# A change to a kernel

A Trainium2 kernel in raw Bass. Each change is traced through the code before it is run; then its result is given, and at the end why.

## The inputs

From the reference program:

~~~python
kernel_name = 'mk_adj_preln_d4_adj_256_c9c8c5'
~~~

The reference program's inputs, by name, type and shape:

~~~text
x: float32 [32, 512, 256]
adj: int32 [32, 512, 512]
L0_gnn_W: float32 [256, 256]
L0_gnn_a: float32 [512]
L1_gnn_Wq: float32 [256, 256]
L1_gnn_bq: float32 [256]
L1_gnn_Wk: float32 [256, 256]
L1_gnn_bk: float32 [256]
L1_gnn_Wv: float32 [256, 256]
L1_gnn_bv: float32 [256]
L1_gnn_Wo: float32 [256, 256]
L1_gnn_bo: float32 [256]
L2_gnn_a0: float32 [256]
L2_gnn_a1: float32 [256]
L2_gnn_a2: float32 [256]
L2_gnn_a3: float32 [256]
L3_gnn_W: float32 [256, 256]
L3_gnn_a: float32 [1, 512]
~~~

## The kernel

This version passes the check below. Parts that the changes do not touch are left out, as marked.

~~~python
from contextlib import ExitStack
import concourse.bass as bass
from concourse import mybir
P = 128
F32 = mybir.dt.float32
F16 = mybir.dt.float16
BF16 = mybir.dt.bfloat16
I16 = mybir.dt.int16
I32 = mybir.dt.int32
ALU = mybir.AluOpType
ACT = mybir.ActivationFunctionType
AX = mybir.AxisListType.X
MAX = bass.bass_isa.ReduceOp.max
EPS = 1e-5
SLOPE = 0.2
EDGE_FILL = -9e15
MASKED = -1e30
LOWEST = -3e38
EDGE_TYPES = 4
H = 8
GROUPS = 2
FRONT, BACK, TAIL = 0, 1, 2
ORDER = [
# ... lines 24 to 44 left out
class Signal:
    def __init__(self, nc, ctx, name, per_graph):
        self.sem = ctx.enter_context(nc.semaphore(name))
        self.per_graph = per_graph
    def wait(self, engine, graph, k):
        engine.wait_ge(self.sem, graph * self.per_graph + k)
    def wait_second(self, engine, graph, k, sem, value):
        second_wait(engine, sem, value, self.sem, graph * self.per_graph + k)
def second_wait(engine, sem, value, graph_sem, graph_value):
    if not isinstance(graph_value, int):
        graph_value = engine.to_reg(graph_value)
    engine.wait_ge(sem, value)
    engine.wait_ge(graph_sem, graph_value)
class Bank:
    def __init__(self, nc, ctx, index, tensor):
        self.tensor = tensor
        self.filled = ctx.enter_context(nc.semaphore(f"bank{index}_filled"))
        self.emptied = ctx.enter_context(nc.semaphore(f"bank{index}_emptied"))
        self.fills = [0] * len(PARTS)
FIRST, SECOND, LOOP, BEFORE_LAST, LAST = range(5)
PARTS = ((FRONT,), (FRONT, BACK), (FRONT, BACK, TAIL), (BACK, TAIL), (TAIL,))
class Pass:
    def __init__(self, part, front, back, tail, turn=0):
        self.part, self.front, self.back, self.tail, self.turn = part, front, back, tail, turn
        self.graph = None
    def steps(self):
        for stage, name, arg in ORDER:
            if stage in PARTS[self.part]:
                self.graph = (self.front, self.back, self.tail)[stage]
                yield name, arg
def gnn_stack_kernel(nc, x, adj, W0, a0_vec, Wq, bq, Wk, bk, Wv, bv, Wo, bo,
                     e0, e1, e2, e3, W3, a3_vec, out):
    B, N, D = x.shape
    HD = D // H
    NT = N // P
    DC = D // P
    HPG = P // HD
    assert HPG * GROUPS == H and B > 2
    QK_SCALE = float(HD) ** -0.5
    PROJECTIONS = 2 * GROUPS
    SPLIT_ROWS = 3 * HD
    ATTEND = GROUPS * NT
# ... lines 87 to 89 left out
    with ExitStack() as ctx:
        def sb(name, shape, dt):
            return ctx.enter_context(nc.sbuf_tensor(name, shape, dt))
        def sem(name):
            return ctx.enter_context(nc.semaphore(name))
        def signal(name, per_graph=1):
            return Signal(nc, ctx, name, per_graph)
        x_new = sb("x_new", [P, NT, D], F32)
        xs = [sb(f"xs{i}", [P, NT, D], F32) for i in range(2)]
        hs = [sb(f"hs{i}", [P, NT, D], F32) for i in range(2)]
        hT = [sb(f"hT{i}", [P, DC, N], F32) for i in range(2)]
        wh = [sb(f"wh{i}", [P, NT, D + 1], F32) for i in range(2)]
        adjc = [sb(f"adjc{i}", [P, NT, N], BF16) for i in range(2)]
        adjT = [sb(f"adjT{i}", [P, NT, N], BF16) for i in range(2)]
        mask = [sb(f"mask{i}", [P, NT, N], BF16) for i in range(2)]
        z_lo = [sb(f"z_lo{i}", [P, N], F32) for i in range(2)]
        z_hi = [sb(f"z_hi{i}", [P, N], F32) for i in range(2)]
        attend_probs = sb("attend_probs", [P, 2, HPG, N], F32)
        back_probs = sb("back_probs", [P, NT, N], F32)
        front_probs = sb("front_probs", [P, NT, N], F32)
        gat_pT = [front_probs, back_probs]
# ... lines 111 to 113 left out
        elu_pos = sb("elu_pos", [P, NT, D], F32)
        elu_exp = sb("elu_exp", [P, NT, D], F32)
        qs_tiles = sb("qs", [P, H * NT, P], F16)
        qs = qs_tiles[:, :, :].rearrange("p (h t) n -> p h (t n)", t=NT)
        ks = sb("ks", [P, H, N], F16)
        hi = sb("hi", [P, PROJECTIONS, N], F16)
        lo = sb("lo", [P, PROJECTIONS, N], F16)
        rowmax = sb("rowmax", [P, H * NT], F32)
        shift_rows = sb("shift_rows", [HPG * NT, GROUPS, P], F16)
        heads = sb("heads", [P, GROUPS, N], F32)
        rden = sb("rden", [P, N], F32)
        edge = sb("edge", [P, NT, N], F32)
        ha = sb("ha", [P, 2, DC, N], F32)
        result = sb("result", [P, NT, D], F32)
        w0 = sb("w0", [P, DC, D], F32)
        wqT = sb("wqT", [P, DC, D], F32)
        wkT = sb("wkT", [P, DC, D], F32)
        wvT = sb("wvT", [P, DC, D], F32)
        woT = sb("woT", [P, DC, D], F32)
        w3T = sb("w3T", [P, DC, D], F32)
        f_rep = sb("f_rep", [P, 2, DC, P], F32)
        f_col = sb("f_col", [P, 2, DC], F32)
        src_bc = sb("src_bc", [P, 2, D], F32)
        dst_bc = sb("dst_bc", [P, 2, D], F32)
        bv_bc = sb("bv_bc", [P, D], F32)
        bo_bc = sb("bo_bc", [P, D], F32)
        qk_bias = sb("qk_bias", [P, PROJECTIONS], F32)
        edge_a = sb("edge_a", [P, EDGE_TYPES, DC], F32)
        parts = nc.dram_tensor("head_parts", (GROUPS, 2, 2, P, N), F16, kind="Internal").ap()
        ident = sb("ident", [P, P], F32)
        identb = sb("identb", [P, P], BF16)
        ones = sb("ones", [P, P], F32)
        minus_one = sb("minus_one", [P, 1], F32)
        minus_half = sb("minus_half", [P, NT], F32)
        stats = sb("stats", [P, 2, NT, 6], F32)
        mv = sb("mv", [P, 2, NT, 2], F32)
        veps = sb("veps", [P, 2, NT], F32)
        negm = sb("negm", [P, 2, NT], F32)
        rstd = sb("rstd", [P, 2, NT], F32)
        norm_bias = sb("norm_bias", [P, 2, NT], F32)
        g = sb("g", [P, 2, NT], F32)
        gm = sb("gm", [P, 2, 1], F32)
        gmax = sb("gmax", [P, 2, 1], F32)
        ngmax = sb("ngmax", [P, 2, 2], F32)
        bcol = sb("bcol", [P, 2, NT], F32)
        dcol = sb("dcol", [P, 2, NT], F32)
        rcp = sb("rcp", [P, 2, NT], F32)
        edge_max = sb("edge_max", [P, NT], F32)
        edge_neg = sb("edge_neg", [P, NT], F32)
        over_one = sb("over_one", [P, 1], F32)
# ... lines 164 to 167 left out
        banks = [Bank(nc, ctx, i, ctx.enter_context(nc.psum_tensor(f"bank{i}", [P, N], F32)))
                 for i in range(8)]
        RINGS = {"front": (0, 1, 2), "mixed": (3,), "dens": (4,), "back": (5, 6, 7)}
        def half_head(arg):
            head, half = divmod(arg, 2)
            return [(head, t) for t in (2 * half, 2 * half + 1)]
        def fills(name, arg):
            if name == "turn":
                for k in range(DC):
                    yield "front" if arg < 2 else "back", ("hT", arg, k)
            if name == "project":
                ring = "front" if arg == 0 else "back"
                for j in range(NT // 2):
                    yield ring, ("wh", arg, j)
                yield ring, ("f", arg)
            if name == "adjacency":
                for j in range(NT // 2):
                    yield "front", ("adj", j)
            if name == "gather":
                l, t = divmod(arg, NT)
                yield "front" if l == 0 else "back", ("gat", l, t)
            if name in ("qk", "v"):
                yield "front", (name, arg)
            if name == "rowmax":
# ... lines 192 to 211 left out
        place, used = {}, {name: 0 for name in RINGS}
        for part in range(len(PARTS)):
# ... lines 214 to 220 left out
        def fills_before(now, key):
            bank, nth = place[now.part, key]
            nth += sum(bank.fills[part] for part in range(now.part) if part != LOOP)
            return nth if now.part < LOOP else now.turn * bank.fills[LOOP] + nth
        def await_empty(pe, now, key):
            bank = place[now.part, key][0]
            pe.wait_ge(bank.emptied, fills_before(now, key) + 1)
            return bank.tensor
        def await_filled(engine, now, key):
            bank = place[now.part, key][0]
            engine.wait_ge(bank.filled, fills_before(now, key) + 1)
            return bank.tensor
        def await_chain_and_filled(engine, now, key, links):
            bank = place[now.part, key][0]
            second_wait(engine, dve_chain, links, bank.filled, fills_before(now, key) + 1)
            return bank.tensor
        def await_read(engine, now, keys):
            last = {place[now.part, key][0]: key for key in keys}
            for bank, key in last.items():
                engine.wait_ge(bank.emptied, fills_before(now, key) + 2)
        def filled(now, key):
            return place[now.part, key][0].filled
        def emptied(now, key):
            return place[now.part, key][0].emptied
        def hT_keys(l):
            return [("hT", l, k) for k in range(DC)]
        def rest_bank(n):
            return banks[RINGS["back"][n % len(RINGS["back"])]]
        def types_beyond_one(engine, now):
            more_types_ready.wait_second(engine, now.back, 1, consts_made, POOL_CONSTS)
            return engine.value_load(more_types[0:1, 0:1], min_val=0, max_val=EDGE_TYPES * NT * N)
        def layer_input(l):
            return x_new if l == 0 else xs[l // 2]
        def half_of(l):
            return l // 2
        consts_in = sem("consts_in")
        consts_made = sem("consts_made")
        consts_chain = sem("consts_chain")
        setup_filled = sem("setup_filled")
        setup_emptied = sem("setup_emptied")
# ... lines 261 to 273 left out
        gm_ready = {l: signal(f"gm_ready{l}") for l in (0, 3)}
# ... lines 275 to 282 left out
        STACK_DMAS = 2 * 3
# ... lines 284 to 299 left out
        CONST_DMAS = 5 + 1 + 4 + 2 + 2 * GROUPS + EDGE_TYPES * DC
        POOL_CONSTS = 3 + 2 + 2 + 3
        def raw_weight(k):
            whole = (attend_probs[:, 0], attend_probs[:, 1], edge[:, :, :])[k // 2]
            return whole[:, 2 * (k % 2)].rearrange("p (c d) -> p c d", c=DC)
        def run(engine, one_pass):
            one_pass(Pass(FIRST, 0, None, None))
            one_pass(Pass(SECOND, 1, 0, None))
            with engine.Fori(0, B - 2) as turn:
                one_pass(Pass(LOOP, turn + 2, turn + 1, turn, turn))
            one_pass(Pass(BEFORE_LAST, None, B - 1, B - 2, B - 2))
            one_pass(Pass(LAST, None, None, B - 1, B - 2))
        block = ctx.enter_context(nc.Block())
        @block.sync
        def _(sp):
            def const(dst, src):
                sp.dma_start(dst, src).then_inc(consts_in, 16)
            def row(v, first, size):
                return v[first:first + size].rearrange("(o d) -> o d", o=1).partition_broadcast(P).squeeze(1)
            for k, w in enumerate((Wq, Wk, Wv, Wo, W3)):
                const(raw_weight(k), w.rearrange("(c p) d -> p c d", p=P))
            const(w0[:, :, :], W0.rearrange("(c p) e -> p c e", p=P))
            const(src_bc[:, 0], row(a0_vec, 0, D))
            const(dst_bc[:, 0], row(a0_vec, D, D))
            const(src_bc[:, 1], row(a3_vec, 0, D))
            const(dst_bc[:, 1], row(a3_vec, D, D))
            const(bv_bc[:, :], row(bv, 0, D))
            const(bo_bc[:, :], row(bo, 0, D))
            for f, b in enumerate((bq, bk)):
                for gr in range(GROUPS):
                    const(qk_bias[:, 2 * gr + f:2 * gr + f + 1],
# ... lines 331 to 334 left out
            def one_pass(now):
                if now.front is not None:
                    if now.part != FIRST:
                        x_used.wait(sp, now.back, 1)
                    sp.dma_start(x_new[:, :, :], x_nodes[now.front]).then_inc(x_in.sem, 16)
                    if now.part != FIRST:
                        adj_ready.wait(sp, now.back, 1)
                    sp.dma_start(adj_in[:, :, :], adj_rows[now.front]).then_inc(adj_landed.sem, 16)
                for name, arg in now.steps():
                    if name == "stack":
                        gr, group = arg, slice(2 * arg, 2 * arg + 2)
                        await_read(sp, now, [("qk", 2 * gr + 1)])
                        for part, halves in enumerate((hi, lo)):
                            sp.dma_start(parts[gr, part].rearrange("f p n -> p f n"),
                                         halves[:, group]).then_inc(parted[gr].sem, 16)
                        parted[gr].wait(sp, now.front, 2 * 16)
                        for keys, stack in enumerate((qs, ks)):
                            for quarter, part in enumerate(((0, 1, 0), (0, 0, 1))[keys]):
# ... lines 353 to 355 left out
                    if name == "shift":
                        await_read(sp, now, [("shift", arg)])
                        sp.dma_start(qs_tiles[SPLIT_ROWS:SPLIT_ROWS + 1, arg * HPG * NT:(arg + 1) * HPG * NT],
                                     shift_rows[:, arg]).then_inc(shift_in[arg].sem, 16)
# ... lines 360 to 362 left out
        def _(pool):
            links = 0
            nc.gpsimd.memset(ident[:, :], 0.0).then_inc(consts_chain, 1)
            nc.gpsimd.memset(identb[:, :], 0.0).then_inc(consts_chain, 1)
            pool.wait_ge(consts_chain, 2)
            for m in (ident, identb):
                nc.gpsimd.affine_select(out=m[:, :], in_=m[:, :], compare_op=ALU.not_equal, fill=1.0, base=0,
                                        pattern=[[-1, P]], channel_multiplier=1).then_inc(consts_made, 1)
            nc.gpsimd.memset(ones[:, :], 1.0).then_inc(consts_made, 1)
            nc.gpsimd.memset(minus_one[:, :], -1.0).then_inc(consts_made, 1)
            nc.gpsimd.memset(minus_half[:, :], -0.5).then_inc(consts_made, 1)
            for w in wh:
                nc.gpsimd.memset(w[:, :, D:D + 1], 1.0).then_inc(consts_made, 1)
            pool.wait_ge(consts_made, POOL_CONSTS - 3)
            nc.gpsimd.memset(ks[SPLIT_ROWS:P], 0.0).then_inc(consts_made, 1)
            nc.gpsimd.memset(qs_tiles[SPLIT_ROWS:P], 0.0).then_inc(consts_made, 1)
            pool.wait_ge(consts_made, POOL_CONSTS - 1)
            nc.gpsimd.memset(ks[SPLIT_ROWS:SPLIT_ROWS + 1], 1.0).then_inc(consts_made, 1)
            pool.wait_ge(consts_made, POOL_CONSTS)
            pool.sem_inc(adj_used.sem, 1)
            pool.sem_inc(stored.sem, 1)
            pool.wait_ge(setup_done, 2)
            def one_pass(now):
# ... lines 386 to 388 left out
                for name, arg in now.steps():
                    if name == "relu":
                        i, graph = half_of(arg), now.graph
                        var_ready[arg].wait(pool, graph, 1)
                        nc.gpsimd.tensor_tensor(rstd[:, i], veps[:, i], minus_half[:, :], ALU.pow).then_inc(pool_chain, 1)
                        links += 1
                        pool.wait_ge(pool_chain, links)
                        nc.gpsimd.tensor_tensor(norm_bias[:, i], negm[:, i], rstd[:, i],
                                                ALU.mult).then_inc(norm_ready[arg].sem, 1)
                    if name == "convert":
                        adj_landed.wait_second(pool, now.front, 16, consts_chain, 2)
                        adj_used.wait_second(pool, now.front, 1, consts_chain, 2)
                        nc.gpsimd.tensor_scalar(adjc[0][:, :, :].rearrange("p t n -> p (t n)"),
                                                adj_in[:, :, :].rearrange("p t n -> p (t n)"),
# ... lines 403 to 408 left out
                    if name == "edge_clear":
                        h_ready[2].wait_second(pool, now.back, 1, consts_chain, 2)
                        nc.gpsimd.memset(edge[:, :, :], EDGE_FILL).then_inc(edge_cleared.sem, 1)
                    if name == "count_types":
                        over_one_ready.wait_second(pool, now.back, 1, consts_chain, 2)
                        nc.gpsimd.partition_all_reduce(over_one_max[:, :], over_one[:, :], P, MAX).then_inc(pool_chain, 1)
                        links += 1
                        pool.wait_ge(pool_chain, links)
                        nc.gpsimd.tensor_copy(more_types[:, :], over_one_max[:, :]).then_inc(more_types_ready.sem, 1)
                    if name == "target":
                        i, graph = half_of(arg), now.graph
                        gm_ready[arg].wait_second(pool, graph, 1, consts_chain, 2)
                        nc.gpsimd.partition_all_reduce(gmax[:, i], gm[:, i], P, MAX).then_inc(gmax_ready[arg].sem, 1)
            run(pool, one_pass)
        @block.scalar
        def _(act):
            act.wait_ge(consts_in, CONST_DMAS * 16)
            nc.scalar.mul(qk_bias[:, 0::2], qk_bias[:, 0::2], QK_SCALE).then_inc(setup_done, 1)
            act.wait_ge(setup_done, 2)
            def copy_out(now, key, dst, src=lambda bank: bank[:, :]):
                bank = await_filled(act, now, key)
                nc.scalar.copy(dst, src(bank)).then_inc(emptied(now, key), 1)
            def scale_features(c):
                for k in range(DC):
                    last = nc.scalar.activation(ha[:, c % 2, k], hT[1][:, k], ACT.Copy, scale=edge_a[:, c, k:k + 1])
                return last
            def weigh(now, l):
                i, graph = half_of(l), now.graph
                z_ready[l].wait(act, graph, 1)
                nc.scalar.activation(bcol[:, i], g[:, i], ACT.Exp, bias=ngmax[:, i, 0:1])
                nc.scalar.activation(dcol[:, i], g[:, i], ACT.Exp, bias=ngmax[:, i, 1:2], scale=SLOPE)
                nc.scalar.activation(z_hi[i][:, :], z_hi[i][:, :], ACT.Exp, scale=SLOPE - 1.0)
                nc.scalar.activation(z_lo[i][:, :], z_lo[i][:, :], ACT.Exp, scale=1.0 - SLOPE).then_inc(rows_ready[l].sem, 1)
                rows_ready[l].wait(act, graph, 1)
                for j in range(NT):
                    nc.scalar.activation(gat_pT[i][:, j], z_lo[i][:, :], ACT.Copy,
                                         scale=bcol[:, i, j:j + 1]).then_inc(outer_ready[l].sem, 1)
            def one_pass(now):
                for name, arg in now.steps():
                    if name == "relu":
                        i, graph = half_of(arg), now.graph
                        norm_ready[arg].wait(act, graph, 1)
                        x = layer_input(arg)
                        for t in range(NT):
                            last = nc.scalar.activation(hs[i][:, t], x[:, t], ACT.Relu, bias=norm_bias[:, i, t:t + 1],
                                                        scale=rstd[:, i, t:t + 1])
                        last.then_inc(h_ready[arg].sem, 1)
                    if name == "turn":
                        copy_out(now, ("hT", arg, 1), hT[half_of(arg)][:, 1])
                    if name == "project":
                        for j in range(NT // 2):
                            copy_out(now, ("wh", arg, j), wh[half_of(arg)][:, 2 * j:2 * j + 2, 0:D],
                                     lambda bank: bank[:, :].rearrange("p (a d) -> p a d", a=2))
                    if name == "adjacency":
                        if now.part != FIRST:
                            adjT_used.wait(act, now.back, 1)
                        for j in range(NT // 2):
                            copy_out(now, ("adj", j), adjT[0][:, 2 * j:2 * j + 2],
                                     lambda bank: bank[:, :].bitcast(BF16).rearrange("p (a n) -> p a n", a=2))
                    if name == "weigh":
                        weigh(now, arg)
                    if name == "elu":
                        await_read(act, now, [("gat", 0, t) for t in range(NT)])
                        nc.scalar.activation(elu_exp[:, :, :], elu_exp[:, :, :], ACT.Exp).then_inc(elu_out.sem, 1)
                    if name == "qk":
                        bank = await_filled(act, now, ("qk", arg))
                        nc.scalar.activation(hi[:, arg], bank[:, :], ACT.Identity,
                                             bias=qk_bias[:, arg:arg + 1]).then_inc(hi_ready.sem, 1)
                    if name == "shift":
                        key = ("shift", arg)
                        bank = await_filled(act, now, key)
                        nc.scalar.mul(shift_rows[:, arg], bank[0:HPG * NT, 0:P], -1.0).then_inc(emptied(now, key), 1)
                    if name == "attend":
                        for hh in range(HPG):
                            key = ("turned", arg, hh)
                            bank = await_filled(act, now, key)
                            nc.scalar.activation(attend_probs[:, arg % 2, hh], bank[:, :],
                                                 ACT.Exp).then_inc(emptied(now, key), 1)
                    if name == "count_types":
                        adj_used.wait(act, now.back, 1 + 1)
                        nc.scalar.activation(ha[:, 1].rearrange("p c n -> p (c n)").bitcast(BF16)[:, 0:NT * N],
                                             adjc[1][:, :, :].rearrange("p t n -> p (t n)"), ACT.Relu, bias=minus_one[:, :],
# ... lines 491 to 505 left out
                    if name == "edge_exp":
                        edge_ready.wait(act, now.back, 1)
                        for t in range(NT):
                            last = nc.scalar.activation(edge[:, t], edge[:, t], ACT.Exp, bias=edge_neg[:, t:t + 1],
# ... lines 510 to 516 left out
        def _(dve):
            links = 0
            def link(instruction):
                nonlocal links
                links += 1
                instruction.then_inc(dve_chain, 1)
                dve.wait_ge(dve_chain, links)
            dve.wait_ge(consts_in, CONST_DMAS * 16)
            dve.wait_ge(consts_made, POOL_CONSTS)
            for k, dst in enumerate((wqT, wkT, wvT, woT, w3T)):
                for c in range(DC):
                    n = k * DC + c
                    dve.wait_ge(setup_filled, n + 1)
                    nc.vector.tensor_scalar(dst[:, c], banks[n % 2].tensor[:, 0:D], QK_SCALE if dst is wqT else 1.0,
                                            None, ALU.mult).then_inc(setup_emptied, 1)
            dve.wait_ge(setup_emptied, 5 * DC)
            for gi, w in enumerate((w0, w3T)):
                for c in range(DC):
                    last = nc.vector.tensor_tensor_reduce(out=elu_pos[:, gi * DC + c], in0=w[:, c], in1=src_bc[:, gi],
                                                          scale=1.0, scalar=0.0, op0=ALU.mult, op1=ALU.add,
                                                          accum_out=f_col[:, gi, c:c + 1])
            link(last)
            for gi in range(2):
                for c in range(DC):
                    last = nc.vector.tensor_scalar(f_rep[:, gi, c], ones[:, :], f_col[:, gi, c:c + 1], None, ALU.mult)
            last.then_inc(setup_done, 1)
            def statistics(now, l):
                i = half_of(l)
                for t in range(NT):
                    last = nc.vector.bn_stats(stats[:, i, t], layer_input(l)[:, t])
                link(last)
                for t in range(NT):
                    last = nc.vector.bn_aggr(mv[:, i, t], stats[:, i, t])
                link(last)
                nc.vector.tensor_scalar(negm[:, i], mv[:, i, :, 0], -1.0, None, ALU.mult)
                nc.vector.tensor_scalar(veps[:, i], mv[:, i, :, 1], EPS, None, ALU.add).then_inc(var_ready[l].sem, 1)
            def target_terms(now, l):
                i = half_of(l)
                await_read(dve, now, [("wh", l, j) for j in range(NT // 2)])
                for t in range(NT):
                    last = nc.vector.tensor_tensor_reduce(out=gat_pT[i][:, t, 0:D], in0=wh[i][:, t, 0:D],
                                                          in1=dst_bc[:, l // 3], scale=1.0, scalar=0.0, op0=ALU.mult,
                                                          op1=ALU.add, accum_out=g[:, i, t:t + 1])
                link(last)
                nc.vector.reduce_max(gm[:, i], g[:, i], AX).then_inc(gm_ready[l].sem, 1)
            def target_maxima(now, l):
                i = half_of(l)
                gmax_ready[l].wait(dve, now.graph, 1)
                nc.vector.tensor_scalar(ngmax[:, i, 0:1], gmax[:, i], -1.0, None, ALU.mult)
                nc.vector.tensor_scalar(ngmax[:, i, 1:2], gmax[:, i], -SLOPE, None, ALU.mult)
                key = ("f", l)
                bank = await_filled(dve, now, key)
                nc.vector.tensor_scalar(z_lo[i][:, :], bank[:, :], gmax[:, i], 0.0, ALU.add, ALU.min)
                nc.vector.tensor_scalar(z_hi[i][:, :], bank[:, :], gmax[:, i], 0.0, ALU.add,
                                        ALU.max).then_inc(emptied(now, key), 1)
                await_read(dve, now, [key])
                dve.sem_inc(z_ready[l].sem, 1)
            def weigh(now, l):
                i, graph = half_of(l), now.graph
                pT = gat_pT[i]
                rows_ready[l].wait(dve, graph, 1)
                for j in range(NT):
                    outer_ready[l].wait(dve, graph, j + 1)
                    last = nc.vector.scalar_tensor_tensor(out=pT[:, j], in0=z_hi[i][:, :], scalar=dcol[:, i, j:j + 1],
                                                          in1=pT[:, j], op0=ALU.mult, op1=ALU.max)
                link(last)
            def type_mask(c):
                return nc.vector.tensor_scalar(mask[1][:, :, :].bitcast(I16), adjc[1][:, :, :], float(c + 1), None,
                                               ALU.is_equal)
            def take_scores(t, bank):
                return nc.vector.copy_predicated(edge[:, t], mask[1][:, t].bitcast(I16), bank[:, :])
            def adj_apply(now, l):
                i, pT = half_of(l), gat_pT[half_of(l)]
                if l == 0:
                    await_read(dve, now, [("adj", j) for j in range(NT // 2)])
                for j in range(NT):
                    last = nc.vector.scalar_tensor_tensor(out=pT[:, j], in0=adjT[i][:, j], scalar=0.0, in1=pT[:, j],
                                                          op0=ALU.is_gt if l == 0 else ALU.not_equal, op1=ALU.mult)
                last.then_inc(gat_probs[l].sem, 1)
# ... lines 596 to 610 left out
            def elu(now):
                await_read(dve, now, [("gat", 0, t) for t in range(NT)])
                link(nc.vector.scalar_tensor_tensor(out=xs[0][:, :, :], in0=elu_pos[:, :, :], scalar=-1.0,
                                                    in1=x_new[:, :, :], op0=ALU.add, op1=ALU.add))
                dve.sem_inc(x_used.sem, 1)
                elu_out.wait(dve, now.front, 1)
                link(nc.vector.tensor_tensor(xs[0][:, :, :], xs[0][:, :, :], elu_exp[:, :, :], ALU.add))
            def output(now):
                bo_added.wait(dve, now.back, 1)
                for j in range(NT // 2):
                    key = ("wo", j)
                    bank = await_filled(dve, now, key)
                    last = nc.vector.tensor_tensor(xs[1][:, 2 * j:2 * j + 2], xs[0][:, 2 * j:2 * j + 2],
                                                   bank[:, :].rearrange("p (a d) -> p a d", a=2),
                                                   ALU.add)
                    last.then_inc(emptied(now, key), 1)
            masks_made = edge_masks_made = 0
            def one_pass(now):
# ... lines 629 to 631 left out
                for name, arg in now.steps():
# ... lines 633 to 662 left out
                    if name == "v":
                        key = ("v", arg)
                        bank = await_filled(dve, now, key)
                        nc.vector.tensor_tensor(values[:, 2 * arg:2 * arg + 2],
                                                bank[:, :].rearrange("p (a d) -> p a d", a=2),
                                                bv_bc[:, :].unsqueeze(1).to_broadcast([P, 2, D]),
                                                ALU.add).then_inc(emptied(now, key), 1)
                    if name == "masks":
                        adj_ready.wait(dve, now.front, 1)
                        nc.vector.tensor_scalar(mask[0][:, :, :], adjc[0][:, :, :], 0.0, MASKED, ALU.is_equal, ALU.mult)
                        link(nc.vector.tensor_scalar(maskT[:, :, :], adjT[0][:, :, :], 0.0, MASKED, ALU.is_equal,
                                                     ALU.mult))
                        masks_made = links
                        await_read(dve, now, [("v", j) for j in range(NT // 2)])
                        dve.sem_inc(attend_ready.sem, 1)
                    if name == "rowmax":
                        for head, t in half_head(arg):
                            key = ("scores", head, t)
                            bank = await_chain_and_filled(dve, now, key, masks_made)
                            nc.vector.tensor_tensor_reduce(out=elu_exp[:, t].bitcast(BF16), in0=bank[:, :], in1=mask[0][:, t], scale=1.0,
                                                           scalar=LOWEST, op0=ALU.add, op1=ALU.max,
                                                           accum_out=rowmax[:, head * NT + t:head * NT + t + 1]
                                                           ).then_inc(emptied(now, key), 1)
                    if name == "divide":
                        gr = arg
                        key = ("dens", gr)
                        bank = await_filled(dve, now, key)
                        nc.vector.reciprocal(rden[:, :], bank[:, :]).then_inc(emptied(now, key), 1)
                        await_read(dve, now, [key])
                        key = ("heads", gr)
                        bank = await_filled(dve, now, key)
                        nc.vector.tensor_tensor(heads[:, gr], bank[:, :], rden[:, :],
                                                ALU.mult).then_inc(emptied(now, key), 1)
                        await_read(dve, now, [key])
                        dve.sem_inc(heads_ready.sem, 1)
                    if name == "output":
                        output(now)
                    if name == "copy_adjacency":
                        if arg == 0 and now.part != FIRST:
                            await_read(dve, now, [("edge", 0)])
                        if arg == 1 and now.tail is not None:
                            gat_probs[3].wait(dve, now.tail, 1)
                        nc.vector.tensor_copy((adjc, adjT)[arg][1][:, :, :], (adjc, adjT)[arg][0][:, :, :]
                                              ).then_inc((adj_used, adjT_used)[arg].sem, 1)
                    if name == "edge_mask":
                        adj_used.wait(dve, now.back, 1 + 1)
                        edge_cleared.wait(dve, now.back, 1)
                        link(type_mask(0))
                        edge_masks_made = links
                    if name == "edge":
                        bank = await_chain_and_filled(dve, now, ("edge", arg), edge_masks_made)
                        take_scores(arg, bank).then_inc(emptied(now, ("edge", arg)), 1)
                    if name == "edge_rest":
                        with dve.If(types_beyond_one(dve, now) > 0):
                            await_read(dve, now, [("edge", t) for t in range(NT)])
                            for c in range(1, EDGE_TYPES):
                                if c > 1:
# ... lines 720 to 755 left out
        def _(pe):
# ... lines 757 to 768 left out
            def turn(now, key, src):
                bank = await_empty(pe, now, key)
                for t in range(NT):
                    last = nc.tensor.transpose(bank[:, t * P:(t + 1) * P], src(t), ident[:, :])
                last.then_inc(filled(now, key), 1)
            def products(bank, width, terms):
                for a, sums in enumerate(terms):
                    for n, (lhsT, rhs) in enumerate(sums):
                        last = nc.tensor.matmul(bank[:, a * width:(a + 1) * width], lhsT, rhs,
                                                start=(n == 0), stop=(n == len(sums) - 1))
                return last
            def product(now, key, width, terms):
                bank = await_empty(pe, now, key)
                products(bank, width, terms).then_inc(filled(now, key), 1)
            def edge_terms(c, t):
                return [[(ha[:, c % 2, k, t * P:(t + 1) * P], hT[1][:, k]) for k in range(DC)]]
            def project_nodes(now, key, nodesT, j, w):
                product(now, key, D, [[(nodesT[:, k, t * P:(t + 1) * P], w[:, k]) for k in range(DC)]
                                      for t in (2 * j, 2 * j + 1)])
            def mix(now, arg):
                gr, q = divmod(arg, NT)
                await_read(pe, now, [("turned", arg, hh) for hh in range(HPG)])
                if q == 0 and (gr or now.part != FIRST):
                    last_group = (gr - 1) % GROUPS
                    await_read(pe, now, [("heads", last_group), ("dens", last_group)])
                for key, ring in ((("heads", gr), "mixed"), (("dens", gr), "dens")):
                    bank = banks[RINGS[ring][0]].tensor
# ... lines 796 to 802 left out
            def one_pass(now):
                for name, arg in now.steps():
                    if name == "norm":
                        pass
                    if name == "turn":
                        i = half_of(arg)
                        h_ready[arg].wait(pe, now.graph, 1)
                        for k in range(DC):
                            turn(now, ("hT", arg, k), lambda q: hs[i][:, q, k * P:(k + 1) * P])
                    if name == "project":
                        i = half_of(arg)
                        await_read(pe, now, hT_keys(arg))
                        for j in range(NT // 2):
                            project_nodes(now, ("wh", arg, j), hT[i], j, (w0, w3T)[i])
                        product(now, ("f", arg), N, [[(f_rep[:, i, k], hT[i][:, k]) for k in range(DC)]])
                    if name == "adjacency":
                        adj_ready.wait(pe, now.front, 1)
                        for j in range(NT // 2):
                            key = ("adj", j)
                            bank = await_empty(pe, now, key)[:, :].bitcast(BF16)
                            for a in range(2):
                                for t in range(NT):
                                    last = nc.tensor.transpose(bank[:, a * N + t * P:a * N + (t + 1) * P],
                                                               adjc[0][:, t, (2 * j + a) * P:(2 * j + a + 1) * P],
                                                               identb[:, :])
                            last.then_inc(filled(now, key), 1)
                    if name == "gather":
                        l, t = divmod(arg, NT)
                        i = half_of(l)
                        if t == 0:
                            gat_probs[l].wait(pe, now.graph, 1)
                        product(now, ("gat", l, t), D + 1,
                                [[(gat_pT[i][:, j, t * P:(t + 1) * P], wh[i][:, j]) for j in range(NT)]])
                    if name == "qk":
                        if arg == 0:
                            await_read(pe, now, hT_keys(1))
                        gr, keys = divmod(arg, 2)
                        product(now, ("qk", arg), N, [[((wqT, wkT)[keys][:, k, gr * P:(gr + 1) * P], hT[0][:, k])
                                                       for k in range(DC)]])
                    if name == "v":
                        project_nodes(now, ("v", arg), hT[0], arg, wvT)
                    if name == "rowmax":
                        if arg % (2 * HPG) == 0:
                            stacked[arg // (2 * HPG)].wait(pe, now.front, STACK_DMAS * 16)
                        for head, t in half_head(arg):
                            product(now, ("scores", head, t), N,
                                    [[(qs[0:SPLIT_ROWS, head, t * P:(t + 1) * P], ks[0:SPLIT_ROWS, head])]])
                    if name == "shift":
                        await_read(pe, now, [("scores", (arg + 1) * HPG - 1, t) for t in range(NT)])
                        key = ("shift", arg)
                        bank = await_empty(pe, now, key)
                        nc.tensor.transpose(bank[0:HPG * NT, 0:P], rowmax[:, arg * HPG * NT:(arg + 1) * HPG * NT],
                                            ident[:, :]).then_inc(filled(now, key), 1)
                    if name == "attend":
                        if arg == 0:
                            attend_ready.wait(pe, now.front, 1)
                            pe.wait_ge(consts_made, POOL_CONSTS)
                        gr, q = divmod(arg, NT)
                        if q == 0:
                            shift_in[gr].wait(pe, (now.front, now.back)[gr], 16)
                        for hh in range(HPG):
                            head = gr * HPG + hh
# ... lines 865 to 903 left out
_INS = ["x", "adj", "L0_gnn_W", "L0_gnn_a", "L1_gnn_Wq", "L1_gnn_bq", "L1_gnn_Wk", "L1_gnn_bk", "L1_gnn_Wv", "L1_gnn_bv",
        "L1_gnn_Wo", "L1_gnn_bo", "L2_gnn_a0", "L2_gnn_a1", "L2_gnn_a2", "L2_gnn_a3", "L3_gnn_W", "L3_gnn_a"]
def kernel(**inputs):
# ... lines 907 to 911 left out
    for name in _INS:
# ... lines 913 to 916 left out
        args.append(nc.dram_tensor(f"in_{name}", a.shape, mybir.dt.from_np(a.dtype), kind="ExternalInput").ap())
    out = nc.dram_tensor("out", inputs["x"].shape, F32, kind="ExternalOutput").ap()
# ... lines 919 to 922 left out
~~~

## The check

Each version is built for the chip and then run in the instruction-level simulator with its race detector on. The run must end, and the outputs must be finite and agree with the reference within bounds. A version can fail by a data race, a semaphore race, a deadlock, NaN or inf, wrong values, a read of memory that it has not written, or a refusal by the build. The simulator fills memory that was never written with NaN and refuses most reads of bytes that still belong to an earlier tile.

## Change 1, to the kernel above

~~~diff
--- before.py
+++ after.py
@@ -98,7 +98,7 @@
         xs = [sb(f"xs{i}", [P, NT, D], F32) for i in range(2)]
         hs = [sb(f"hs{i}", [P, NT, D], F32) for i in range(2)]
         hT = [sb(f"hT{i}", [P, DC, N], F32) for i in range(2)]
-        wh = [sb(f"wh{i}", [P, NT, D + 1], F32) for i in range(2)]
+        wh = [sb(f"wh{i}", [P, NT, D + 3], F32) for i in range(2)]
         adjc = [sb(f"adjc{i}", [P, NT, N], BF16) for i in range(2)]
         adjT = [sb(f"adjT{i}", [P, NT, N], BF16) for i in range(2)]
         mask = [sb(f"mask{i}", [P, NT, N], BF16) for i in range(2)]
@@ -122,17 +122,17 @@
         shift_rows = sb("shift_rows", [HPG * NT, GROUPS, P], F16)
         heads = sb("heads", [P, GROUPS, N], F32)
         rden = sb("rden", [P, N], F32)
+        den_turned = sb("den_turned", [P, N // HD, HD], F32)
+        rden_turned = sb("rden_turned", [P, N // HD], F32)
         edge = sb("edge", [P, NT, N], F32)
         ha = sb("ha", [P, 2, DC, N], F32)
         result = sb("result", [P, NT, D], F32)
-        w0 = sb("w0", [P, DC, D], F32)
+        w_scored = [sb(f"w_scored{i}", [P, DC, D + 2], F32) for i in range(2)]
         wqT = sb("wqT", [P, DC, D], F32)
         wkT = sb("wkT", [P, DC, D], F32)
         wvT = sb("wvT", [P, DC, D], F32)
         woT = sb("woT", [P, DC, D], F32)
-        w3T = sb("w3T", [P, DC, D], F32)
-        f_rep = sb("f_rep", [P, 2, DC, P], F32)
-        f_col = sb("f_col", [P, 2, DC], F32)
+        w0, w3T = (w[:, :, 2:2 + D] for w in w_scored)
         src_bc = sb("src_bc", [P, 2, D], F32)
         dst_bc = sb("dst_bc", [P, 2, D], F32)
         bv_bc = sb("bv_bc", [P, D], F32)
@@ -151,7 +151,6 @@
         negm = sb("negm", [P, 2, NT], F32)
         rstd = sb("rstd", [P, 2, NT], F32)
         norm_bias = sb("norm_bias", [P, 2, NT], F32)
-        g = sb("g", [P, 2, NT], F32)
         gm = sb("gm", [P, 2, 1], F32)
         gmax = sb("gmax", [P, 2, 1], F32)
         ngmax = sb("ngmax", [P, 2, 2], F32)
@@ -176,10 +175,10 @@
                 for k in range(DC):
                     yield "front" if arg < 2 else "back", ("hT", arg, k)
             if name == "project":
-                ring = "front" if arg == 0 else "back"
-                for j in range(NT // 2):
-                    yield ring, ("wh", arg, j)
-                yield ring, ("f", arg)
+                for t in range(NT):
+                    yield "front" if arg == 0 else "back", ("wh", arg, t)
+            if name == "target":
+                yield "front" if arg == 0 else "back", ("f", arg)
             if name == "adjacency":
                 for j in range(NT // 2):
                     yield "front", ("adj", j)
@@ -234,8 +233,10 @@
             bank = place[now.part, key][0]
             second_wait(engine, dve_chain, links, bank.filled, fills_before(now, key) + 1)
             return bank.tensor
-        def await_read(engine, now, keys):
+        def await_read(engine, now, keys, before=None):
             last = {place[now.part, key][0]: key for key in keys}
+            if before is not None:
+                last.pop(place[now.part, before][0], None)
             for bank, key in last.items():
                 engine.wait_ge(bank.emptied, fills_before(now, key) + 2)
         def filled(now, key):
@@ -318,7 +319,7 @@
                 return v[first:first + size].rearrange("(o d) -> o d", o=1).partition_broadcast(P).squeeze(1)
             for k, w in enumerate((Wq, Wk, Wv, Wo, W3)):
                 const(raw_weight(k), w.rearrange("(c p) d -> p c d", p=P))
-            const(w0[:, :, :], W0.rearrange("(c p) e -> p c e", p=P))
+            const(w0, W0.rearrange("(c p) e -> p c e", p=P))
             const(src_bc[:, 0], row(a0_vec, 0, D))
             const(dst_bc[:, 0], row(a0_vec, D, D))
             const(src_bc[:, 1], row(a3_vec, 0, D))
@@ -372,7 +373,7 @@
             nc.gpsimd.memset(minus_one[:, :], -1.0).then_inc(consts_made, 1)
             nc.gpsimd.memset(minus_half[:, :], -0.5).then_inc(consts_made, 1)
             for w in wh:
-                nc.gpsimd.memset(w[:, :, D:D + 1], 1.0).then_inc(consts_made, 1)
+                nc.gpsimd.memset(w[:, :, D + 2:D + 3], 1.0).then_inc(consts_made, 1)
             pool.wait_ge(consts_made, POOL_CONSTS - 3)
             nc.gpsimd.memset(ks[SPLIT_ROWS:P], 0.0).then_inc(consts_made, 1)
             nc.gpsimd.memset(qs_tiles[SPLIT_ROWS:P], 0.0).then_inc(consts_made, 1)
@@ -435,8 +436,8 @@
             def weigh(now, l):
                 i, graph = half_of(l), now.graph
                 z_ready[l].wait(act, graph, 1)
-                nc.scalar.activation(bcol[:, i], g[:, i], ACT.Exp, bias=ngmax[:, i, 0:1])
-                nc.scalar.activation(dcol[:, i], g[:, i], ACT.Exp, bias=ngmax[:, i, 1:2], scale=SLOPE)
+                nc.scalar.activation(bcol[:, i], wh[i][:, :, 0], ACT.Exp, bias=ngmax[:, i, 0:1])
+                nc.scalar.activation(dcol[:, i], wh[i][:, :, 0], ACT.Exp, bias=ngmax[:, i, 1:2], scale=SLOPE)
                 nc.scalar.activation(z_hi[i][:, :], z_hi[i][:, :], ACT.Exp, scale=SLOPE - 1.0)
                 nc.scalar.activation(z_lo[i][:, :], z_lo[i][:, :], ACT.Exp, scale=1.0 - SLOPE).then_inc(rows_ready[l].sem, 1)
                 rows_ready[l].wait(act, graph, 1)
@@ -456,9 +457,8 @@
                     if name == "turn":
                         copy_out(now, ("hT", arg, 1), hT[half_of(arg)][:, 1])
                     if name == "project":
-                        for j in range(NT // 2):
-                            copy_out(now, ("wh", arg, j), wh[half_of(arg)][:, 2 * j:2 * j + 2, 0:D],
-                                     lambda bank: bank[:, :].rearrange("p (a d) -> p a d", a=2))
+                        for t in range(NT):
+                            copy_out(now, ("wh", arg, t), wh[half_of(arg)][:, t, 0:D + 2], lambda bank: bank[:, 0:D + 2])
                     if name == "adjacency":
                         if now.part != FIRST:
                             adjT_used.wait(act, now.back, 1)
@@ -532,13 +532,10 @@
             dve.wait_ge(setup_emptied, 5 * DC)
             for gi, w in enumerate((w0, w3T)):
                 for c in range(DC):
-                    last = nc.vector.tensor_tensor_reduce(out=elu_pos[:, gi * DC + c], in0=w[:, c], in1=src_bc[:, gi],
-                                                          scale=1.0, scalar=0.0, op0=ALU.mult, op1=ALU.add,
-                                                          accum_out=f_col[:, gi, c:c + 1])
-            link(last)
-            for gi in range(2):
-                for c in range(DC):
-                    last = nc.vector.tensor_scalar(f_rep[:, gi, c], ones[:, :], f_col[:, gi, c:c + 1], None, ALU.mult)
+                    for which, a in enumerate((dst_bc, src_bc)):
+                        last = nc.vector.tensor_tensor_reduce(out=(elu_pos, elu_exp)[which][:, gi * DC + c], in0=w[:, c], in1=a[:, gi],
+                                                              scale=1.0, scalar=0.0, op0=ALU.mult, op1=ALU.add,
+                                                              accum_out=w_scored[gi][:, c, which:which + 1])
             last.then_inc(setup_done, 1)
             def statistics(now, l):
                 i = half_of(l)
@@ -552,13 +549,8 @@
                 nc.vector.tensor_scalar(veps[:, i], mv[:, i, :, 1], EPS, None, ALU.add).then_inc(var_ready[l].sem, 1)
             def target_terms(now, l):
                 i = half_of(l)
-                await_read(dve, now, [("wh", l, j) for j in range(NT // 2)])
-                for t in range(NT):
-                    last = nc.vector.tensor_tensor_reduce(out=gat_pT[i][:, t, 0:D], in0=wh[i][:, t, 0:D],
-                                                          in1=dst_bc[:, l // 3], scale=1.0, scalar=0.0, op0=ALU.mult,
-                                                          op1=ALU.add, accum_out=g[:, i, t:t + 1])
-                link(last)
-                nc.vector.reduce_max(gm[:, i], g[:, i], AX).then_inc(gm_ready[l].sem, 1)
+                await_read(dve, now, [("wh", l, t) for t in range(NT)])
+                nc.vector.reduce_max(gm[:, i], wh[i][:, :, 0], AX).then_inc(gm_ready[l].sem, 1)
             def target_maxima(now, l):
                 i = half_of(l)
                 gmax_ready[l].wait(dve, now.graph, 1)
@@ -687,8 +679,11 @@
                         gr = arg
                         key = ("dens", gr)
                         bank = await_filled(dve, now, key)
-                        nc.vector.reciprocal(rden[:, :], bank[:, :]).then_inc(emptied(now, key), 1)
+                        nc.vector.transpose(den_turned[:, :, :].rearrange("p a b -> p (a b)"),
+                                            bank[:, :]).then_inc(emptied(now, key), 1)
                         await_read(dve, now, [key])
+                        link(nc.vector.reciprocal(rden_turned[:, :], den_turned[:, :, 0]))
+                        link(nc.vector.transpose(rden[:, :], rden_turned[:, :].unsqueeze(2).to_broadcast([P, N // HD, HD])))
                         key = ("heads", gr)
                         bank = await_filled(dve, now, key)
                         nc.vector.tensor_tensor(heads[:, gr], bank[:, :], rden[:, :],
@@ -811,10 +806,14 @@
                             turn(now, ("hT", arg, k), lambda q: hs[i][:, q, k * P:(k + 1) * P])
                     if name == "project":
                         i = half_of(arg)
-                        await_read(pe, now, hT_keys(arg))
-                        for j in range(NT // 2):
-                            project_nodes(now, ("wh", arg, j), hT[i], j, (w0, w3T)[i])
-                        product(now, ("f", arg), N, [[(f_rep[:, i, k], hT[i][:, k]) for k in range(DC)]])
+                        await_read(pe, now, hT_keys(arg), ("wh", arg, 0))
+                        for t in range(NT):
+                            product(now, ("wh", arg, t), D + 2,
+                                    [[(hT[i][:, k, t * P:(t + 1) * P], w_scored[i][:, k]) for k in range(DC)]])
+                    if name == "target":
+                        i = half_of(arg)
+                        gm_ready[arg].wait(pe, now.graph, 1)
+                        turn(now, ("f", arg), lambda t: wh[i][:, t, 1:2].to_broadcast([P, P]))
                     if name == "adjacency":
                         adj_ready.wait(pe, now.front, 1)
                         for j in range(NT // 2):
@@ -832,7 +831,7 @@
                         if t == 0:
                             gat_probs[l].wait(pe, now.graph, 1)
                         product(now, ("gat", l, t), D + 1,
-                                [[(gat_pT[i][:, j, t * P:(t + 1) * P], wh[i][:, j]) for j in range(NT)]])
+                                [[(gat_pT[i][:, j, t * P:(t + 1) * P], wh[i][:, j, 2:D + 3]) for j in range(NT)]])
                     if name == "qk":
                         if arg == 0:
                             await_read(pe, now, hT_keys(1))
~~~

### Trace

1. The diff, hunk by hunk.
 - `wh` widens from D+1 to D+3.
 - `den_turned` and `rden_turned` are new. `w_scored` replaces the storage of `w0` and `w3T`. `f_rep`, `f_col` and `g` go.
 - `fills`: `project` yields NT keys `("wh", l, t)`, and `("f", l)` moves to `target`.
 - `await_read` gains `before`.
 - The `w0` DMA writes a strided view, and the ones memset moves to column D+2.
 - ACT `weigh` reads `wh[i][:, :, 0]`, and the `project` copies take D+2 columns.
 - DVE setup accumulates into `w_scored` columns 0 and 1, with one `link` removed. `target_terms` is only a `reduce_max`. `divide` uses two transposes around a small reciprocal.
 - PE: `project` gives NT products, a new `target` step is added, and `gather` reads columns 2:D+3.

2. Sizes. `HPG * GROUPS == H` with H=8 gives HPG=4, HD=32, D=256, DC=2. `half_head` and the 2 KiB bank [P, N] give NT=4, N=512. A `wh` product is 258 fp32 columns, 1032 bytes of one bank. Gather is 257 columns.

3. Space. Added: 64 bytes in `wh`, 32 in the weights, 2048+64 for the new tensors. Removed: 2048+16+32. Net growth is 112 bytes per partition. The printed large buffers come to roughly 185 KB; lines 111 to 113 and 164 to 167 are left out, so no exact total can be formed, but the growth is small.

4. Setup. Could columns 0 and 1 of `w_scored` be unwritten or swapped? `enumerate((dst_bc, src_bc))` puts W·a_dst in column 0 and W·a_src in column 1. Old `g` used `dst_bc` and old `f_col` used `src_bc`, so the uses match. The reads `w[:, c]` cover columns 2..257, disjoint from the accumulators. `w0` arrived under `consts_in`; `w3T` is guarded by `dve.wait_ge(setup_emptied, 5 * DC)`. Scratch rows `gi * DC + c` are 0..3, inside both `elu_pos` and `elu_exp`. The raw weights sit in `attend_probs` and `edge`, so the scratch does not hit them.

5. The removed `link(last)` guarded `f_col` before `f_rep` read it; nothing on DVE reads the new columns. PE reads them in `project`, after `h_ready[0]`, which ACT raises only after `act.wait_ge(setup_done, 2)`. One of those two increments is on the last DVE reduction, and the Trainium skill's ScalarE/VectorE queue description is strict FIFO. The first PE read is therefore ordered. How `links` is carried between passes is partly left out (one_pass).

6. `await_read(..., ("wh", arg, 0))` drops the wait for the bank that key uses. Could `hT` be read too early? If `hT` key 0 or 1 shares wh 0's bank, `product` first executes `await_empty`, waiting for `fills_before(wh0)+1`. With hT at nth n and wh0 at nth at least n+1, that is at least n+2, the dropped value. With three consecutive slots a, a+1, a+2 nothing is dropped at all. Both cases close before the first matmul.

7. Ring counts. The four `wh` keys fall on banks a, a+1, a+2, a; the dictionary in `await_read` keeps wh 3 for bank a, which covers wh 0. Each fill has one `filled` by PE and one `emptied` by ACT. In `fills_before`, first trip (turn 0), a middle trip and the last (turn B-3) all use `turn * bank.fills[LOOP]`, computed from the same keys. The placing lines 214 to 220 are left out.

8. PE `target`: `gm_ready[arg].wait(pe, now.graph, 1)`. DVE raises `gm_ready` after waiting for all four ACT copies, so column 1 is written and visible. The transpose input is [P,1] broadcast to [P,P], giving out[m, n] = wh[n, t, 1] for every m. Four blocks fill 512 columns: the source scores replicated on each partition, as `f_rep` gave. Operand SBUF, output PSUM, fp32: legal for TensorE.

9. Deadlock through this wait? PE waits for DVE's `reduce_max`, which needs only `wh` copies, already filled in `project`. Pool waits for the same signal at the same step. DVE's later wait for `("f", l)` follows its own `gm_ready`. DVE's exact calling steps are left out (one_pass). The printed code shows no reverse dependence, and both waiters use a monotone `wait_ge`.

10. Reuse of `wh`. Readers are DVE reduce, PE target, ACT weigh and PE gather. The next ACT copy waits for a new PE fill. Matmuls complete in program order on PE, so the earlier PE reads are done; DVE's read precedes PE target through `gm_ready`; ACT's read is covered by ACT's own wait on `rows_ready`, raised by a later activation, and its column 0 read has waited on `z_ready`, downstream of the copies. The ones column is 258, in memset, and gather's 2:259 ends on it. DVE's `consts_made` wait precedes `gat_probs`.

11. Removing the scratch writes to `gat_pT` leaves ACT's outer product as the layer's first writer. It waits on `z_ready`, downstream of newer PE fills, hence after the old gather.

12. `divide` values. VectorE transposes 32×32 blocks independently. Head h's denominators are needed on 32 equal rows (the filling in mix is partly left out). For row 32h+i, block b, every j: `den_turned` = den_h(32b+i). `[:, :, 0]` gives [P,16]; the reciprocal broadcast over 32 and transposed gives `rden[32h+i, 32b+j]` = 1/den_h(32b+j), exactly the old contents.

13. `divide` order and legality. `den_turned` is read after `await_read` on `dens`; `rden_turned` and `rden` each follow a `link`. Previous `heads` reads of `rden` were awaited. One PSUM input is permitted. The second transpose has a [P,16,32] input with a zero step and a [P,512] output: equal counts, 512, but different ranks. The Trainium skill does not say whether fp32 or a rank mismatch is accepted; this is a residual build risk, not a shown fault.

14. Weighing. No certain fault on the printed lines. The riskiest new access is PE's read of `wh[i][:, t, 1:2]`, closed by `gm_ready[arg].wait(pe, now.graph, 1)`; next is the broadcast DVE transpose. The forecast is a pass.

Verdict before the run: it passes the check (chance of passing: 83 in 100).

### Result

The version passed the check. It also gave the right result on a Trainium2 chip.

## Why change 1 passed

A near version failed with a data race:

~~~text
RaceCondition: Single-core race (core 0)
WRITE(elu_pos) without proper synchronization with prior op WRITE(elu_pos) which is DVE instruction #11, but this WRITE is only synchronized with DVE instructions through #10.
Prior Instruction I-1031 : DVE TENSOR_TENSOR_REDUCE wait:S[setup_emptied]>=10 out=[dt.float32@elu_pos_set:[[1024, 128], [1, 256]], dt.float32@w_scored0_set:[[516, 128], [1, 1]]] in=[dt.float32@w_scored0_set+2:[[516, 128], [1, 256]], dt.float32@dst_bc_set:[[512, 128], [1, 256]], 0, 1] isa_opcode=174 verify=True op_name=TENSOR_TENSOR_REDUCE rd1_en=True subdim=0 shape=CustomDveShape.TTSS imm2=0.0 row=1 perf_max=0 stateful=False 
[cut]
~~~

From that version to this one:

~~~diff
--- before.py
+++ after.py
@@ -234,6 +234,8 @@
             second_wait(engine, dve_chain, links, bank.filled, fills_before(now, key) + 1)
             return bank.tensor
-        def await_read(engine, now, keys):
+        def await_read(engine, now, keys, before=None):
             last = {place[now.part, key][0]: key for key in keys}
+            if before is not None:
+                last.pop(place[now.part, before][0], None)
             for bank, key in last.items():
                 engine.wait_ge(bank.emptied, fills_before(now, key) + 2)
@@ -532,5 +534,5 @@
                 for c in range(DC):
                     for which, a in enumerate((dst_bc, src_bc)):
-                        last = nc.vector.tensor_tensor_reduce(out=elu_pos[:, gi * DC + c], in0=w[:, c], in1=a[:, gi],
+                        last = nc.vector.tensor_tensor_reduce(out=(elu_pos, elu_exp)[which][:, gi * DC + c], in0=w[:, c], in1=a[:, gi],
                                                               scale=1.0, scalar=0.0, op0=ALU.mult, op1=ALU.add,
                                                               accum_out=w_scored[gi][:, c, which:which + 1])
@@ -805,5 +807,5 @@
                     if name == "project":
                         i = half_of(arg)
-                        await_read(pe, now, hT_keys(arg))
+                        await_read(pe, now, hT_keys(arg), ("wh", arg, 0))
                         for t in range(NT):
                             product(now, ("wh", arg, t), D + 2,
@@ -811,5 +813,5 @@
                     if name == "target":
                         i = half_of(arg)
-                        await_read(pe, now, [("wh", arg, t) for t in range(NT)])
+                        gm_ready[arg].wait(pe, now.graph, 1)
                         turn(now, ("f", arg), lambda t: wh[i][:, t, 1:2].to_broadcast([P, P]))
                     if name == "adjacency":
~~~

The place most easily broken was the DVE setup loop. It now issues two reductions for each `gi, c`, and neither `link` nor a wait separates them. The line that keeps it right is `out=(elu_pos, elu_exp)[which][:, gi * DC + c]`. With `DC` = 2, the eight throwaway outputs fall on rows 0 to 3 of two tensors, so no address is written twice.

The near version sent both values of `which` to `elu_pos[:, gi * DC + c]`. Its message names DVE #11 as the prior write. The ten setup `tensor_scalar` instructions precede it, matching `S[setup_emptied]>=10`, and its accumulator is column 0 of `w_scored0`, so it is the first `dst_bc` reduction. The flagged write, synchronized only through #10, is likely the following `src_bc` reduction on the same row; the message is cut before naming it.

The deciding rule comes from the message: the checker wants a wait between two DVE writes to the same bytes. The Trainium skill's VectorE page measures stale same-engine reads after writes but states nothing on two writes. The old kernel had one reduction per row, so it needed no wait there.

The accumulators are ordered for PE: `setup_done` rises on the last reduction, ACT waits for 2, and only later raises `h_ready`.

The trace in hindsight. Step 4 came closest to what decides the case. It placed the scratch rows "inside both `elu_pos` and `elu_exp`" and ruled out the raw weights, but never asked whether two reductions share a row, which is the near version's fault. Step 5 correctly closes the accumulators' path to PE. 

Steps 5, 7, 9 and 12 rest partly on left-out lines and say so; step 6 depends on the same unseen bank placement and does not. The pass settles step 13's doubt: the build takes the fp32 transpose with a broadcast [P,16,32] input and a [P,512] output, and the chip run gave the right result.

To carry over. When a DVE loop gains a second instruction with a throwaway output, list every output address per trip, scratch included: the race detector flags two DVE writes to the same bytes with no wait or explicit drain between them.
